# A change to a kernel

A Trainium2 kernel in raw Bass. Each change is traced through the code before it is run; then its result is given, and at the end why.

## The inputs

From the reference program:

~~~python
kernel_name = 'mk_perceiver_d2_seqx_r8_5a59be'
~~~

The reference program's inputs, by name, type and shape:

~~~text
x: float32 [16, 64, 256]
ctx_512: float32 [16, 1601, 64]
L0_xattn_Wq: float32 [2048, 256]
L0_xattn_w_kc_q: float32 [16, 128, 192]
L0_xattn_w_kc_kv: float32 [16, 128, 64]
L0_xattn_W_qr: float32 [16, 192, 64]
L0_xattn_W_kr: float32 [16, 64, 64]
L0_xattn_Wo: float32 [256, 2048]
L0_attn_W_q: float32 [256, 256]
L0_attn_W_k: float32 [256, 256]
L0_attn_W_v: float32 [256, 256]
L0_attn_W_o: float32 [256, 256]
L0_ffn_gate_w: float32 [16, 256]
L0_ffn_w_gate: float32 [16, 256, 176]
L0_ffn_w_up: float32 [16, 256, 176]
L0_ffn_w_down: float32 [16, 176, 256]
L0_ffn_sw_gate: float32 [256, 352]
L0_ffn_sw_up: float32 [256, 352]
L0_ffn_sw_down: float32 [352, 256]
L1_xattn_Wq: float32 [256, 256]
L1_xattn_Wkv_expand: float32 [512, 64]
L1_xattn_Wout: float32 [256, 256]
L1_attn_ln_w: float32 [256]
L1_attn_ln_b: float32 [256]
L1_attn_Wk: float32 [256, 256]
L1_attn_Wv: float32 [256, 256]
L1_attn_Wr: float32 [256, 256]
L1_attn_Wo: float32 [256, 256]
L1_attn_mix_k: float32 [256]
L1_attn_mix_v: float32 [256]
L1_attn_mix_r: float32 [256]
L1_attn_time_decay: float32 [256]
L1_attn_current_token_weight: float32 [256]
L1_ffn_gate_w: float32 [64, 256]
L1_ffn_gu_w: float32 [64, 128, 256]
L1_ffn_dp_w: float32 [64, 256, 64]
L1_ffn_sh_gate_w: float32 [64, 256]
L1_ffn_sh_up_w: float32 [64, 256]
L1_ffn_sh_down_w: float32 [256, 64]
L1_ffn_sh_gate1_w: float32 [1, 256]
~~~

## The kernel

This version passes the check below. Parts that the changes do not touch are left out, as marked.

~~~python
from contextlib import ExitStack
import concourse.bass as bass
from concourse import mybir
F32 = mybir.dt.float32
F32R = mybir.dt.float32r
BF16 = mybir.dt.bfloat16
ALU = mybir.AluOpType
ACT = mybir.ActivationFunctionType
AX = mybir.AxisListType
P = 128
BATCH, SEQ, HID = 16, 64, 256
TOK = BATCH * SEQ
TILES = TOK // P
HC = HID // P
BLK = 512
EPS = 1e-5
NEG = -1.0e30
HEADS = 16
KEYS, DC, DCQ, RR, DK = 1601, 64, 192, 64, 128
KT = -(-KEYS // P)
# ... lines 21 to 26 left out
DH = HID // HEADS
# ... lines 28 to 37 left out
def chain(eng, sem):
    n = [0]
    def link(ins):
        n[0] += 1
        ins.then_inc(sem, 1)
        eng.wait_ge(sem, n[0])
    return link
def layernorm(nc, sems, name, X, ident, outs, affine=None, s_affine=None, grow=None, loads=None, x_load=None):
    with ExitStack() as ctx:
        sb = lambda n, s, d=F32: ctx.enter_context(nc.sbuf_tensor(f"{name}_{n}", s, d))
        sem = lambda n: sems(f"{name}_{n}")
        xn = sb("xn", [P, TILES, HID])
        stats = sb("stats", [P, TILES, 6])
        mv = sb("mv", [P, TILES, 2])
        var, sd, r0, t0, rstd, again = (sb(n, [P, TILES]) for n in ("var", "sd", "r0", "t0", "rstd", "again"))
        psT = [ctx.enter_context(nc.psum_tensor(f"{name}_psT{i}", [P, BLK], F32)) for i in range(4)]
        s_dve, s_var, s_sd, s_xn, s_tr, s_hi, s_lo = (
            sem(n) for n in ("dve", "var", "sd", "xn", "tr", "hi", "lo"))
        with nc.Block() as block:
            @block.sync
            def _(sp):
                if loads is not None:
                    loads(sp)
# ... lines 61 to 63 left out
                def inverse_root(n, dst):
                    dve.wait_ge(s_sd, n + 1)
                    link(dve.reciprocal(r0[:, :], sd[:, :]))
                    link(dve.tensor_tensor(t0[:, :], r0[:, :], r0[:, :], ALU.mult))
                    link(dve.tensor_tensor(t0[:, :], t0[:, :], var[:, :], ALU.mult))
                    link(dve.tensor_scalar(t0[:, :], t0[:, :], -0.5, 1.5, ALU.mult, ALU.add))
                    link(dve.tensor_tensor(dst[:, :], r0[:, :], t0[:, :], ALU.mult))
# ... lines 71 to 110 left out
            def _(pe):
                for g in range(4):
                    c, half = g % 2, g // 2
                    for j in range(4):
                        t = 4 * half + j
                        if c == 0:
                            pe.wait_ge(s_xn, t + 1)
                        last = pe.transpose(psT[g][:, j * P:(j + 1) * P], xn[:, t, c * P:(c + 1) * P], ident[:, :])
                    last.then_inc(s_tr, 1)
# ... lines 120 to 161 left out
    sb = lambda n, s: ctx.enter_context(nc.sbuf_tensor("lw_" + n, s, F32))
# ... lines 163 to 172 left out
        sb = lambda n, s, d=F32: ctx.enter_context(nc.sbuf_tensor("lw_" + n, s, d))
        sem = lambda n: sems("lw_" + n)
# ... lines 175 to 183 left out
        s_t1, s_t1s, s_t2T, s_t2Ts, s_t2, s_t2s, s_mT, s_mTs, s_m, s_ms, s_v, s_vs = (
            sem(n) for n in ("t1", "t1s", "t2T", "t2Ts", "t2", "t2s", "mT", "mTs", "m", "ms", "v", "vs"))
# ... lines 186 to 263 left out
            def _(act):
                for i in range(4):
                    act.wait_ge(s_v, i + 1)
                    act.activation(V[:, 2 * i:2 * i + 2, :].rearrange("p j o -> p (j o)"),
                                   psB[i][:, :], ACT.Copy).then_inc(s_vs, 1)
            @block.sync
            def _(sp):
                sp.wait_ge(s_rope, 2)
                load_latents(sp, src, raw, s_raw, 1)
            @block.gpsimd
            def _(pool):
                for b in range(2):
                    for u in range(len(PIECES)):
                        rope(pool, b, b, u)
def latent_attention(nc, sems, X, xnT, ident, M, V, src, raw, s_raw, KV, rope, s_rope):
    with ExitStack() as ctx:
        sb = lambda n, s, d=F32: ctx.enter_context(nc.sbuf_tensor("la_" + n, s, d))
        sem = lambda n: sems("la_" + n)
# ... lines 282 to 306 left out
        QB = BODY * 2
# ... lines 308 to 408 left out
        with nc.Block() as block:
            @block.sync
            def _(sp):
                def turn(i, n):
                    for k in range(n):
                        sp.wait_ge(s_rope, (i * BODY + k + 2) * 2)
                        load_latents(sp, src, raw, s_raw, i * BODY + k + 2)
                with sp.Fori(0, TURNS - 1) as i:
                    turn(i, BODY)
                turn(TURNS - 1, BODY - 2)
# ... lines 419 to 446 left out
            def _(pe):
# ... lines 448 to 460 left out
                def step(i, qt, last):
# ... lines 462 to 471 left out
                    for n, (kind, slot, g) in enumerate(rounds_of(qt, last)):
                        bank = (psM, psE[2])[n]
# ... lines 474 to 496 left out
            def _(act):
                def misc(number, kind, slot, g, source):
# ... lines 499 to 506 left out
                    else:
                        for b in range(2):
                            for half in range(2):
                                view, bank = q_views(slot, g, half, b, source)
# ... lines 511 to 549 left out
            def _(dve):
# ... lines 551 to 557 left out
                def misc(number, kind, slot, g, source):
# ... lines 559 to 566 left out
                    else:
                        for b in range(2):
                            for half in range(2):
                                view, bank = q_views(slot, g, half, b, source)
# ... lines 571 to 573 left out
                def maxima(u, c0, c1):
# ... lines 575 to 632 left out
        s_o, s_x = sem("o"), sem("x")
        psO = [psS[0], psM]
        with nc.Block() as block:
            @block.tensor
            def _(pe):
                for t in range(TILES):
                    if t >= 2:
                        pe.wait_ge(s_x, t - 1)
                    for pj in range(8):
                        last = pe.matmul(psO[t % 2][:, 0:HID],
                                         ctx_all[:, pj, 2 * t:2 * t + 2, :].rearrange("p b s -> p (b s)"),
                                         V[:, pj, :], start=(pj == 0), stop=(pj == 7))
                    last.then_inc(s_o, 1)
            @block.vector
            def _(dve):
                for t in range(TILES):
                    dve.wait_ge(s_o, t + 1)
                    dve.tensor_tensor(X[:, t, :], X[:, t, :], psO[t % 2][:, 0:HID], ALU.add).then_inc(s_x, 1)
def head_attention(nc, sems, name, X, qin, ident, wq, s_w, mask_value, keys, values, out_w):
    shared = values is None
    with ExitStack() as ctx:
        sb = lambda n, s, d=F32: ctx.enter_context(nc.sbuf_tensor(f"{name}_{n}", s, d))
        sem = lambda n: sems(f"{name}_{n}")
# ... lines 656 to 658 left out
        scale = 1.0 / float(DH) ** 0.5
# ... lines 660 to 663 left out
        HPR = HPC // 2
# ... lines 665 to 689 left out
        s_pool, s_c2, s_z, s_p, s_pe, s_kb, s_kbp, s_s, s_dch, s_D, s_E, s_rs, s_En, s_free = (
            sem(n) for n in ("pool", "c2", "z", "p", "pe", "kb", "kbp", "s", "dch", "D", "E", "rs", "En", "free"))
        s_a, s_ae, s_b, s_be, s_o, s_oe, s_f, s_fe = (sem(n) for n in ("a", "ae", "b", "be", "o", "oe", "f", "fe"))
# ... lines 693 to 704 left out
        with nc.Block() as block:
            @block.gpsimd
            def _(pool):
# ... lines 708 to 750 left out
            def _(pe):
                n = 0
                def bank():
# ... lines 754 to 850 left out
                def scores(T):
# ... lines 852 to 859 left out
                    for c in range(HC):
                        for j in range(2):
                            rows, cols = slice(64 * j, 64 * j + 64), slice(c * HPR * SEQ, (c + 1) * HPR * SEQ)
# ... lines 863 to 884 left out
            def _(act):
# ... lines 886 to 907 left out
                def outputs(T, bank):
                    act.activation(oT[:, :, :].rearrange("p c t -> p (c t)"), bank[:, 0:HID], ACT.Copy).then_inc(s_oe, 1)
# ... lines 910 to 932 left out
            def _(dve):
# ... lines 934 to 963 left out
                def quotients(T):
                    dve.wait_ge(s_be, T + 1)
                    outs = psP[0][:, 0:PAIRS * VW].rearrange("p (j w) -> p j w", w=VW)
                    link(dve.reciprocal(rsx[:, :, :], outs[:, :, 2 * DH:VW]))
                    if T:
                        dve.wait_ge(s_D2, T)
                    dve.tensor_tensor(Os[:, :].rearrange("p (j a d) -> p j a d", j=PAIRS, a=2),
                                      outs[:, :, 0:2 * DH].rearrange("p j (a d) -> p j a d", a=2),
                                      rsx[:, :, :].unsqueeze(3).broadcast_to([P, PAIRS, 2, DH]),
                                      ALU.mult).then_inc(s_o, 1)
# ... lines 974 to 985 left out
                def inverse(T):
                    if T >= 2:
                        dve.wait_ge(s_En, T - 1)
                    dve.reciprocal(rs[T % 2][:, :], sm[:, :]).then_inc(s_rs, 1)
# ... lines 990 to 994 left out
                def residual(T):
                    dve.wait_ge(s_f, T + 1)
                    o = psP[0][:, 0:HID] if shared else psP[1][:, HID:2 * HID]
                    dve.tensor_tensor(X[:, T, :], X[:, T, :], o, ALU.add).then_inc(s_fe, 1)
# ... lines 999 to 1015 left out
def experts(nc, sems, name, X, ident, stream, router, cdram, E, K, NT, gated, out=None, s_out=None):
    with ExitStack() as ctx:
        sb = lambda n, s, d=F32: ctx.enter_context(nc.sbuf_tensor(f"{name}_{n}", s, d))
        sem = lambda n: sems(f"{name}_{n}")
        ps = lambda n: ctx.enter_context(nc.psum_tensor(f"{name}_{n}", [P, BLK], F32))
        EW = router.shape[-1]
# ... lines 1022 to 1034 left out
        xn = sb("xn", [P, TILES, HID])
        stats, mv = sb("stats", [P, TILES, 6]), sb("mv", [P, TILES, 2])
        var, sd, r0, t0, rstd = (sb(n, [P, TILES]) for n in ("var", "sd", "root", "newton", "rstd"))
# ... lines 1038 to 1041 left out
        rw = sb("rw", [P, HC, EW])
# ... lines 1043 to 1068 left out
        s_var, s_sd, s_xn, s_xt, s_xhi, s_xlo = (sem(n) for n in ("var", "sd", "xn", "xt", "xhi", "xlo"))
        LAST = NT - 1
        H = TILES // 2
# ... lines 1072 to 1079 left out
        with nc.Block() as block:
            @block.sync
            def _(sp):
# ... lines 1083 to 1087 left out
                def weights(j):
                    if j >= 4:
                        sp.wait_ge(s_h, 2 * j - 2)
                    for p0, p1, e in segments(j):
                        sp.dma_start(cw[j % 2][p0:p1, :], cdram[e:e + 1, :].broadcast_to([p1 - p0, TOK])
                                     ).then_inc(s_cw[j % 2], 16)
                for j in range(4):
                    load(j)
                for half in range(2):
                    sp.wait_ge(s_cte, half + 1)
                    tok = slice(half * BLK, half * BLK + BLK)
# ... lines 1099 to 1112 left out
            def _(pool):
# ... lines 1114 to 1142 left out
            def _(pe):
                def turned(half):
                    for c in range(HC):
                        for T in range(H * half, H * half + H):
                            if c == 0:
                                pe.wait_ge(s_xn, T + 1)
                            last = pe.transpose(acc[c][half][:, (T % H) * P:(T % H + 1) * P], xn[:, T, c * P:(c + 1) * P],
                                                ident[:, :])
                        last.then_inc(s_xt, 1)
# ... lines 1152 to 1182 left out
                def gate_or_up(o, slot, k, tok, signal):
                    for c in range(HC):
                        cols = slice((2 * k + c) * P, (2 * k + c + 1) * P)
# ... lines 1186 to 1188 left out
                def down(r_done, slot, blk, first, final):
                    cols = [slice(4 * P + oc * P, 5 * P + oc * P) for oc in range(HC)]
# ... lines 1191 to 1252 left out
            def _(act):
# ... lines 1254 to 1258 left out
                def spread(half):
                    act.wait_ge(s_var, half + 1)
                    act.activation(sd[:, H * half:H * half + H], var[:, H * half:H * half + H], ACT.Sqrt).then_inc(s_sd, 1)
                def high(half):
                    for c in range(HC):
                        act.wait_ge(s_xt, HC * half + c + 1)
                        act.activation(xhi[:, c, tokens(half)], acc[c][half][:, :], ACT.Copy).then_inc(s_xhi, 1)
                def logits_out(half):
                    act.wait_ge(s_lt, half + 1)
                    act.activation(LT[0:EW, tokens(half)], acc[0][half][0:EW, :], ACT.Copy).then_inc(s_lte, 1)
                def logits_in(half):
                    act.wait_ge(s_l, half + 1)
                    act.activation(L[:, H * half:H * half + H, :],
                                   acc[1][half][:, :].rearrange("p (t e) -> p t e", t=H)[:, :, 0:EW],
                                   ACT.Copy).then_inc(s_le, 1)
# ... lines 1274 to 1276 left out
                def high_product(j, blk):
# ... lines 1278 to 1281 left out
                    act.activation(hhi[blk][:, :], h[blk][:, :], ACT.Copy).then_inc(s_hhi, 1)
# ... lines 1283 to 1286 left out
                act.wait_ge(s_z, 1)
# ... lines 1288 to 1303 left out
                for half in range(2):
                    act.wait_ge(s_ct, half + 1)
                    act.activation(cT[0:ROWS, tokens(half)], acc[0][half][0:ROWS, :], ACT.Copy).then_inc(s_cte, 1)
# ... lines 1307 to 1319 left out
                for half in range(2):
                    act.wait_ge(s_d, 2 * NT - 1 + half)
                    act.activation(yT[:, 0, tokens(half)], acc[0][half][:, :], ACT.Copy).then_inc(s_ye, 1)
            @block.vector
            def _(dve):
                link = chain(dve, s_dch)
                def variances(half):
                    T = slice(H * half, H * half + H)
                    for n in range(H * half, H * half + H):
                        last = dve.bn_stats(stats[:, n, :], X[:, n, :])
                    link(last)
                    for n in range(H * half, H * half + H):
                        last = dve.bn_aggr(mv[:, n, :], stats[:, n, :])
                    link(last)
                    dve.tensor_scalar(var[:, T], mv[:, T, 1], EPS, None, ALU.add).then_inc(s_var, 1)
                def normalise(half):
                    T = slice(H * half, H * half + H)
                    dve.wait_ge(s_sd, half + 1)
                    link(dve.reciprocal(r0[:, T], sd[:, T]))
                    link(dve.tensor_tensor(t0[:, T], r0[:, T], r0[:, T], ALU.mult))
                    link(dve.tensor_tensor(t0[:, T], t0[:, T], var[:, T], ALU.mult))
                    link(dve.tensor_scalar(t0[:, T], t0[:, T], -0.5, 1.5, ALU.mult, ALU.add))
                    link(dve.tensor_tensor(rstd[:, T], r0[:, T], t0[:, T], ALU.mult))
                    for n in range(H * half, H * half + H):
                        dve.tensor_scalar(xn[:, n, :], X[:, n, :], mv[:, n, 0:1], rstd[:, n:n + 1],
                                          ALU.subtract, ALU.mult).then_inc(s_xn, 1)
                def low(half):
                    for c in range(HC):
                        dve.wait_ge(s_xhi, HC * half + c + 1)
                        dve.tensor_tensor(xlo[:, c, tokens(half)], acc[c][half][:, :],
                                          xhi[:, c, tokens(half)].bitcast(F32), ALU.subtract).then_inc(s_xlo, 1)
                flat = lambda x: x.rearrange("p t e -> p (t e)")
                def ahead(r):
                    dve.wait_ge(s_u, r + 1)
# ... lines 1354 to 1356 left out
                dve.wait_ge(s_r, 16)
                link(dve.tensor_copy(rhi[:, :, :], rw[:, :, :]))
                dve.tensor_tensor(rlo[:, :, :], rw[:, :, :], rhi[:, :, :].bitcast(F32), ALU.subtract).then_inc(s_rs, 1)
# ... lines 1360 to 1367 left out
                dve.wait_ge(s_z, 4 + (0 if gated else 1))
# ... lines 1369 to 1371 left out
                dve.tensor_tensor(ex[:, :, :], logits, wide(m8[:, :, 0:1]), ALU.subtract).then_inc(s_e, 1)
# ... lines 1373 to 1377 left out
                link(dve.tensor_tensor_scan(flat(cum[:, :, :]), flat(rst[:, :, :]), flat(eq[:, :, :]), 0.0, ALU.mult,
                                            ALU.add))
                link(dve.tensor_scalar(need[:, :], need[:, :], -1.0, float(K), ALU.mult, ALU.add))
                ahead(2)
                link(dve.tensor_tensor(cum[:, :, :], cum[:, :, :], need[:, :].unsqueeze(2).broadcast_to([P, TILES, E]),
                                       ALU.is_le))
                link(dve.tensor_tensor(eq[:, :, :], eq[:, :, :], cum[:, :, :], ALU.mult))
                link(dve.tensor_tensor(gt[:, :, :], gt[:, :, :], eq[:, :, :], ALU.add))
# ... lines 1386 to 1388 left out
                link(dve.tensor_reduce(ssum[:, :], ex[:, :, :], AX.X, ALU.add))
                link(dve.reciprocal(rsum[:, :], ssum[:, :]))
                ahead(4)
                last = dve.tensor_tensor(cmb[:, :, 0:E], ex[:, :, :], rsum[:, :].unsqueeze(2).broadcast_to([P, TILES, E]),
                                         ALU.mult)
                if gated:
                    link(dve.tensor_scalar(sg[:, :], sg[:, :], 1.0, None, ALU.add))
                    last = dve.reciprocal(cmb[:, :, E], sg[:, :])
# ... lines 1397 to 1407 left out
                    if r >= 2:
                        dve.wait_ge(s_hlo, r - 1)
                    dve.tensor_tensor(h[blk][:, :], hp[r][:, :], share_of, ALU.mult).then_inc(s_h, 1)
                def tile(j, slot, pair, third):
                    dve.wait_ge(s_cw[pair], 16 * (j - pair))
                    for blk in range(2):
                        r = 2 * j + blk
                        dve.wait_ge(s_u, r + 1)
                        dve.tensor_tensor(t[blk][:, :], psU[blk][:, :], cw[pair][:, tokens(blk)], ALU.mult).then_inc(s_t, 1)
                        dve.wait_ge(s_t, r + 1)
                        dve.wait_ge(s_a, r + 1)
                        dve.wait_ge(s_hlo, r - 1)
                        dve.tensor_tensor(h[blk][:, :], t[blk][:, :], psG[blk][:, :], ALU.mult).then_inc(s_h, 1)
                tiles(dve, tile)
                for half in range(2):
                    dve.wait_ge(s_d, 2 * NT - 1 + half)
                    dve.tensor_copy(yT[:, 1, tokens(half)], acc[1][half][:, :]).then_inc(s_yv, 1)
                    for n, bank in enumerate((psG[half], psU[half])):
                        T = H * half + 2 * n
                        dve.wait_ge(s_tr, 2 * half + n + 1)
# ... lines 1428 to 1580 stand in the diff
        sem = lambda n: nc.alloc_semaphore(n)
        sems = Semaphores(nc)
        X = sb("X", [P, TILES, HID])
        ident = sb("ident", [P, P])
        s_x = [sem(f"x_in{k}") for k in range(2)]
        s_const, s_out = sem("const"), sem("out")
        x_view = src["x"].rearrange("(t p) h -> p t h", p=P)
        with ExitStack() as ctx:
            s1 = lambda n, s, d=F32: ctx.enter_context(nc.sbuf_tensor(n, s, d))
            xnT = s1("xnT", [P, HC, TOK])
            M = s1("M", [P, HC, HEADS, DC])
            V = s1("V", [P, 8, HID])
            table = s1("rope_table", [P, KT, 2 * DC])
            raw = s1("raw", [P, KT, 2 * DC])
            KV = [s1(f"KV{i}", [P, KT + 1, DC]) for i in range(4)]
            s_raw = sems("raw")
            s_tab = sems("rope_tables")
            rope, s_rope = make_rope(nc, sems, ctx, raw, s_raw, table, KV)
            with ExitStack() as wctx:
                w = latent_weight_buffers(nc, wctx)
                s_w = {n: sems("w_" + n) for n in w}
                with nc.Block() as block:
                    @block.gpsimd
                    def _(pool):
                        pool.memset(ident[:, :], 0.0).then_inc(s_const, 1)
                        pool.wait_ge(s_const, 1)
                        pool.affine_select(out=ident[:, :], in_=ident[:, :], compare_op=ALU.not_equal, fill=1.0,
                                           base=0, pattern=[[-1, P]], channel_multiplier=1)
                        pool.memset(raw[:, KT - 1, :], 0.0)
                        for t in KV:
                            pool.memset(t[:, KT, :], 0.0)
                    @block.sync
                    def _(sp):
                        for k in range(2):
                            sp.dma_start(X[:, 4 * k:4 * k + 4, :], x_view[:, 4 * k:4 * k + 4, :]).then_inc(s_x[k], 16)
                def loads(sp):
                    for n in ("wqrT", "wkrT"):
                        sp.dma_start(w[n][:], src[n]).then_inc(s_w[n], 16)
                    sp.dma_start(table[:], src["rope_table"]).then_inc(s_tab, 16)
                    load_latents(sp, src, raw, s_raw, 0)
                    for n in ("wkcqT", "wq", "wkckv", "woT"):
                        sp.dma_start(w[n][:], src[n]).then_inc(s_w[n], 16)
                    sp.wait_ge(s_tab, 16)
                layernorm(nc, sems, "ln0", X, ident, (xnT,), loads=loads, x_load=s_x)
                latent_weights(nc, sems, ident, M, V, w, s_w, src, raw, s_raw, rope, s_rope)
            latent_attention(nc, sems, X, xnT, ident, M, V, src, raw, s_raw, KV, rope, s_rope)
            sems.recycle()
        with ExitStack() as ctx:
            s2 = lambda n, s, d=F32: ctx.enter_context(nc.sbuf_tensor(n, s, d))
            xnT = s2("a0_xnT", [P, HC, TOK])
            w = {n: s2(n, [P, HC, HID]) for n in ("a0_wq", "a0_wk", "a0_wv", "a0_wo")}
            s_w = {n: sems("w_" + n) for n in w}
            def loads(sp):
                for n in w:
                    sp.dma_start(w[n][:], src[n]).then_inc(s_w[n], 16)
            layernorm(nc, sems, "ln1", X, ident, (xnT,), loads=loads)
            head_attention(nc, sems, "a0", X, xnT, ident, w["a0_wq"], list(s_w.values()), -1.0e9,
                           (w["a0_wk"], xnT, w["a0_wv"]), None, w["a0_wo"])
        with ExitStack() as ctx:
            experts(nc, sems, "f0", X, ident, src["f0_stream"], src["f0_router"], cdram[0], 16, 4, 25, False)
            sems.recycle()
        with ExitStack() as ctx:
            s4 = lambda n, s, d=F32: ctx.enter_context(nc.sbuf_tensor(n, s, d))
            xnT = s4("x1_xnT", [P, HC, TOK])
            w = {n: s4(n, [P, HC, HID]) for n in ("x1_wq", "x1_wo")}
            w.update({n: s4(n, [DC, HID]) for n in ("x1_wk", "x1_wv")})
            w["x1_lat"] = s4("x1_lat", [DC, TOK])
            s_w = {n: sems("w_" + n) for n in w}
            def loads(sp):
                for n in w:
                    sp.dma_start(w[n][:], src[n]).then_inc(s_w[n], 16)
            layernorm(nc, sems, "ln3", X, ident, (xnT,), loads=loads)
            head_attention(nc, sems, "x1", X, xnT, ident, w["x1_wq"], list(s_w.values()), NEG,
# ... lines 1654 to 1675 stand in the diff
    import numpy as np
    f = np.float32
    inv = (f(1.0) / np.power(f(10000.0), (np.arange(0, DC, 2, dtype=f) / f(DC)).astype(f)).astype(f)).astype(f)
    angle = (np.arange(KEYS, dtype=f)[:, None] * inv[None, :]).astype(f).astype(np.float64)
    sin = np.repeat(np.sin(angle), 2, axis=-1)
    cos = np.repeat(np.cos(angle), 2, axis=-1)
    sin[:, :DC // 2] *= -1
    tiles = []
    for t in (cos, sin):
        full = np.zeros((KT * P, DC), f)
        full[:KEYS] = t
        tiles.append(np.ascontiguousarray(full.reshape(KT, P, DC).transpose(1, 0, 2)))
    return tiles
def kernel(**inputs):
    import numpy as np
    import concourse.bacc as bacc
    from concourse.bass_utils import run_bass_kernel_spmd
    a = {k: np.asarray(v) for k, v in inputs.items()}
    arrays = layouts(a)
    nc = bacc.Bacc("TRN2", target_bir_lowering=False, num_devices=1)
    arrays = {k: np.ascontiguousarray(v) for k, v in arrays.items()}
    src = {k: nc.dram_tensor("in_" + k, v.shape, mybir.dt.from_np(v.dtype), kind="ExternalInput").ap()
           for k, v in arrays.items()}
    out = nc.dram_tensor("out", (TOK, HID), F32, kind="ExternalOutput").ap()
    cdram = [nc.dram_tensor(n, (e, TOK), F32, kind="Internal").ap() for n, e in (("f0_combine", 17), ("f1_combine", 65))]
    perceiver(nc, src, out, cdram)
    r = run_bass_kernel_spmd(nc, [{"in_" + k: v for k, v in arrays.items()}], core_ids=[0])
    return r.results[0]["out"].reshape(BATCH, SEQ, HID)
def layouts(a):
    import numpy as np
    swapped = np.concatenate([a["ctx_512"][..., DC // 2:], a["ctx_512"][..., :DC // 2]], axis=-1)
    d = {"x": a["x"].reshape(TOK, HID), "ctx": np.concatenate([a["ctx_512"], swapped], axis=-1),
# ... lines 1708 to 1720 left out
    d["x1_lat"] = a["ctx_512"][:, :SEQ].transpose(2, 0, 1).reshape(DC, TOK)
    for n, k in (("k", "Wk"), ("v", "Wv"), ("r", "Wr"), ("o", "Wo")):
        d["tm_w" + n] = by_chunk(a["L1_attn_" + k].T)
    names = ("ln_w", "ln_b", "mix_k", "mix_v", "mix_r", "time_decay", "current_token_weight")
    d["tm_cols"] = np.stack([a["L1_attn_" + n].reshape(HC, P).T for n in names], axis=1)
    def stream(gate, up, down, NT):
        f = np.float32
        s = np.zeros((NT, P, 6 * P), f)
        H = gate.shape[1]
        pad = lambda m, ax: np.pad(m, [(0, NT * P - H if i == ax else 0) for i in range(2)])
# ... lines 1731 to 1734 left out
    E, I, NT = 16, 176, 25
# ... lines 1736 to 1740 left out
    E, I, NT = 64, 64, 33
# ... lines 1742 to 1750 left out
~~~

## The check

Each version is built for the chip and then run in the instruction-level simulator with its race detector on. The run must end, and the outputs must be finite and agree with the reference within bounds. A version can fail by a data race, a semaphore race, a deadlock, NaN or inf, wrong values, a read of memory that it has not written, or a refusal by the build. The simulator fills memory that was never written with NaN and refuses most reads of bytes that still belong to an earlier tile. The race detector takes semaphore waits and drains, with what follows from them, as order. Queue order serves between TensorE's matmuls and transposes, except in the row-tile case below; on another engine it does not order a compute instruction's write after an earlier compute instruction's read, whatever the distance. It also counts as data races, when nothing orders them, two engines on one PSUM bank and 32-partition quadrant, reads included; two matmuls from different row tiles of one tiling mode into one bank and quadrant; and two Pool instructions in which different Q7 cores both read or both write the same 16 partitions, the cores being counted from each operand's start partition. A wait on an engine's compute instruction covers its earlier compute instructions. Most reads of SBUF or PSUM bytes last written under another tensor's name are refused, padding included.

## Change 1, to the kernel above

~~~diff
--- before.py
+++ after.py
@@ -1428,153 +1428,291 @@
                         dve.tensor_tensor(X[:, T:T + 2, :].rearrange("p t d -> p (t d)"),
                                           X[:, T:T + 2, :].rearrange("p t d -> p (t d)"), bank[:, :],
                                           ALU.add).then_inc(s_x, 1)
-def time_mix(nc, sems, X, xT, w, cols, s_w, grow):
+def time_mix(nc, sems, X, ident, w, s_w, cols, s_cols, loads):
     with ExitStack() as ctx:
         sb = lambda n, s, d=F32: ctx.enter_context(nc.sbuf_tensor("tm_" + n, s, d))
         sem = lambda n: sems("tm_" + n)
         full = [P, HC, TOK]
-        sx, dx = sb("sx", full), sb("dx", full)
-        mixed = [sb("xk", full), sb("xv", full), sb("xr", full)]
-        k, v, r = sb("k", full), sb("v", full), sb("r", full)
-        dec = sb("dec", full)
+        NB = BATCH // 2
+        H = TILES // 2
+        xn = sb("xn", [P, TILES, HID])
+        stats, mv = sb("stats", [P, TILES, 6]), sb("mv", [P, TILES, 2])
+        var, sd, r0, t0, rstd, again = (sb(n, [P, TILES]) for n in ("var", "sd", "root", "newton", "rstd", "again"))
+        grow = sb("grow", [P, 2, TILES])
+        xT = sb("xT", [P, HC, BATCH, SEQ + 1])
+        mixer = sb("mixer", [P, 3, 2, HC])
+        wm = [[sb(f"w{m}{k}", [P, HC, HID]) for k in range(2)] for m in range(3)]
+        dec = sb("dec", [P, HC, BLK])
         norm, u = sb("norm", full), sb("u", full)
         shift = sb("shift", [P, 4, HC])
         num, den = sb("num", [P, HC, TOK + 1]), sb("den", [P, HC, TOK + 1])
-        A, B, kv, cv = (sb(n, full) for n in ("A", "B", "kv", "cv"))
+        A, B, kv, cv, inv, newton = (sb(n, full) for n in ("A", "B", "kv", "cv", "inv", "nw"))
         ep, ec, ed, ek = (sb(n, full) for n in ("ep", "ec", "ed", "ek"))
-        rwkv = sb("rwkv", full)
-        bank = [ctx.enter_context(nc.psum_tensor(f"tm_ps{i}", [P, BLK], F32)) for i in range(8)]
-        (s_dch, s_ach, s_mix, s_pr, s_ev, s_pd, s_shift, s_dec, s_start, s_u, s_exp, s_kv, s_cv, s_B, s_rw, s_o, s_x, s_z) = (
-            sem(n) for n in ("dch", "ach", "mix", "pr", "ev", "pd", "shift", "dec", "start", "u", "exp", "kv", "cv", "B",
-                             "rw", "o", "x", "z"))
-        s_grow = sem("grow")
-        starts = lambda x, c: x[:, c, :].rearrange("p (b t) -> p b t", t=SEQ)[:, :, 0:1]
-        rest = lambda x, c: x[:, c, :].rearrange("p (b t) -> p b t", t=SEQ)[:, :, 1:SEQ]
-        before = lambda x, c: x[:, c, :].rearrange("p (b t) -> p b t", t=SEQ)[:, :, 0:SEQ - 1]
+        r, rwkv = sb("r", full), sb("rwkv", full)
+        kr = [[ctx.enter_context(nc.psum_tensor(f"tm_kr{b}{c}", [P, BLK], F32)) for c in range(HC)] for b in range(2)]
+        vs = [[ctx.enter_context(nc.psum_tensor(f"tm_vs{b}{c}", [P, BLK], F32)) for c in range(HC)] for b in range(2)]
+        (s_dch, s_ach, s_pch, s_var, s_sd, s_xn, s_xt, s_xa, s_xd, s_pad, s_mixed, s_pd, s_dec, s_zero, s_grow, s_k, s_v, s_r,
+         s_sig, s_u, s_exp, s_B, s_cv, s_inv, s_rw, s_o, s_x) = (
+            sem(n) for n in ("dch", "ach", "pch", "var", "sd", "xn", "xt", "xa", "xd", "pad", "mixed", "pd", "dec", "zero",
+                             "grow", "k", "v", "r", "sig", "u", "exp", "B", "cv", "inv", "rw", "o", "x"))
+        s_num, s_den, s_A, s_kv, s_ln = (sem(n) for n in ("num", "den", "A", "kv", "ln"))
+        UNITS = [(b, c) for b in range(2) for c in range(HC)]
+        tok = lambda b: slice(b * BLK, b * BLK + BLK)
+        prev = lambda b: slice(b * BLK, b * BLK + BLK)
+        nxt = lambda b: slice(b * BLK + 1, b * BLK + BLK + 1)
+        by_batch = lambda x: x.rearrange("p (b t) -> p b t", t=SEQ)
+        half_x = lambda b, c, back: xT[:, c, NB * b:NB * b + NB, 1 - back:SEQ + 1 - back]
         with nc.Block() as block:
+            @block.sync
+            def _(sp):
+                loads(sp)
             @block.tensor
             def _(pe):
-                for g in range(12):
-                    m, oc, blk = g // 4, g // 2 % 2, g % 2
-                    if g % 4 == 0:
-                        pe.wait_ge(s_w[m], 16)
-                        pe.wait_ge(s_mix, 2 * m + 2)
-                    if g >= 8:
-                        pe.wait_ge(s_ev, g - 7)
-                    for ic in range(HC):
-                        last = pe.matmul(bank[g % 8][:, :], w[m][:, ic, oc * P:(oc + 1) * P],
-                                         mixed[m][:, ic, blk * BLK:(blk + 1) * BLK], start=(ic == 0), stop=(ic == HC - 1))
-                    last.then_inc(s_pr, 1)
-                pe.wait_ge(s_w[3], 16)
-                pe.wait_ge(s_ev, 12)
-                for c in range(HC):
-                    for T in range(TILES):
-                        if T % 4 == 0:
-                            pe.wait_ge(s_rw, 2 * c + T // 4 + 1)
-                        last = pe.matmul(bank[T][:, 0:HID], rwkv[:, c, T * P:(T + 1) * P], w[3][:, c, :],
-                                         start=(c == 0), stop=(c == HC - 1))
+                def turned(b):
+                    for c in range(HC):
+                        for j in range(H):
+                            if c == 0:
+                                pe.wait_ge(s_xn, H * b + j + 1)
+                            last = pe.transpose(vs[b][c][:, j * P:(j + 1) * P], xn[:, H * b + j, c * P:(c + 1) * P],
+                                                ident[:, :])
+                        last.then_inc(s_xt, 1)
+                def project(m, b, c, bank, signal):
+                    n = 0
+                    for back in range(2):
+                        for ic in range(HC):
+                            last = pe.matmul(by_batch(bank[:, :]), wm[m][back][:, ic, c * P:(c + 1) * P], half_x(b, ic, back),
+                                             start=(n == 0), stop=(n == 3))
+                            n += 1
+                    last.then_inc(signal, 1)
+                def outputs(b, c, banks):
+                    pe.wait_ge(s_rw, 2 * b + c + 1)
+                    for n in range(2):
+                        for j in range(2):
+                            T = H * b + 2 * n + j
+                            last = pe.matmul(banks[n][:, j * HID:(j + 1) * HID], rwkv[:, c, T * P:(T + 1) * P], w[3][:, c, :],
+                                             start=(c == 0), stop=(c == HC - 1))
                         if c == HC - 1:
                             last.then_inc(s_o, 1)
+                turned(0)
+                turned(1)
+                pe.wait_ge(s_mixed, 4)
+                pe.wait_ge(s_pad, 1)
+                pe.wait_ge(s_xa, 2)
+                for c in range(HC):
+                    project(0, 0, c, kr[0][c], s_k)
+                pe.wait_ge(s_xa, 3)
+                pe.wait_ge(s_xd, 1)
+                for c in range(HC):
+                    pe.wait_ge(s_mixed, 8)
+                    project(1, 0, c, vs[0][c], s_v)
+                    pe.wait_ge(s_mixed, 12)
+                    pe.wait_ge(s_u, c + 1)
+                    project(2, 0, c, kr[0][c], s_r)
+                for c in range(HC):
+                    project(0, 1, c, kr[1][c], s_k)
+                project(1, 1, 0, vs[1][0], s_v)
+                pe.wait_ge(s_cv, 2)
+                outputs(0, 0, vs[0])
+                outputs(0, 1, vs[0])
+                pe.wait_ge(s_u, 3)
+                project(2, 1, 0, kr[1][0], s_r)
+                project(1, 1, 1, vs[1][1], s_v)
+                pe.wait_ge(s_u, 4)
+                project(2, 1, 1, kr[1][1], s_r)
+                pe.wait_ge(s_sig, 2)
+                outputs(1, 0, kr[0])
+                outputs(1, 1, kr[0])
             @block.scalar
             def _(act):
                 link = chain(act, s_ach)
+                def roots(b):
+                    T = slice(H * b, H * b + H)
+                    for n in range(2):
+                        act.wait_ge(s_var, 2 * b + n + 1)
+                        act.activation(sd[:, T], var[:, T], ACT.Sqrt).then_inc(s_sd, 1)
+                def token_rows(b, c):
+                    act.wait_ge(s_xt, 2 * b + c + 1)
+                    act.activation(half_x(b, c, 0), by_batch(vs[b][c][:, :]), ACT.Identity, scale=cols["ln_w"][:, c:c + 1],
+                                   bias=cols["ln_b"][:, c:c + 1]).then_inc(s_xa, 1)
+                def weights(n, pair, x, y):
+                    b, c = UNITS[n]
+                    t = tok(b)
+                    act.activation(x[:, c, t], u[:, c, t], ACT.Relu, bias=shift[:, 2 * pair, c:c + 1])
+                    link(act.activation(y[:, c, t], u[:, c, t], ACT.Relu, scale=-1.0, bias=shift[:, 2 * pair + 1, c:c + 1]))
+                    act.activation(x[:, c, t], x[:, c, t], ACT.Exp, scale=-1.0).then_inc(s_exp, 1)
+                    act.activation(y[:, c, t], y[:, c, t], ACT.Exp, scale=-1.0).then_inc(s_exp, 1)
+                def both_weights(n):
+                    act.wait_ge(s_u, n + 1)
+                    weights(n, 0, ed, ek)
+                    weights(n, 1, ep, ec)
+                def inverse(n):
+                    b, c = UNITS[n]
+                    act.wait_ge(s_B, n + 1)
+                    act.activation(inv[:, c, tok(b)], B[:, c, tok(b)], ACT.Ln).then_inc(s_ln, 1)
+                    act.wait_ge(s_ln, n + 1)
+                    act.activation(inv[:, c, tok(b)], inv[:, c, tok(b)], ACT.Exp, scale=-1.0).then_inc(s_inv, 1)
+                def receptance(n):
+                    b, c = UNITS[n]
+                    act.wait_ge(s_r, n + 1)
+                    act.activation(r[:, c, tok(b)], kr[b][c][:, :], ACT.Sigmoid).then_inc(s_sig, 1)
+                roots(0)
+                act.wait_ge(s_cols, 16)
+                for c in range(HC):
+                    token_rows(0, c)
+                roots(1)
                 act.activation(shift[:, 0, :], cols["time_decay"][:, :], ACT.Exp).then_inc(s_pd, 1)
-                act.wait_ge(s_shift, 1)
-                for c in range(HC):
-                    act.activation(dec[:, c, :], xT[:, c, :], ACT.Identity, scale=0.0,
-                                   bias=shift[:, 1, c:c + 1]).then_inc(s_dec, 1)
-                def projected(groups):
-                    for g in groups:
-                        m, oc, blk = g // 4, g // 2 % 2, g % 2
-                        act.wait_ge(s_pr, g + 1)
-                        act.activation((k, v, r)[m][:, oc, blk * BLK:(blk + 1) * BLK], bank[g % 8][:, :],
-                                       ACT.Copy if m < 2 else ACT.Sigmoid).then_inc(s_ev, 1)
-                def weights(c, pair, x, y):
-                    act.activation(x[:, c, :], u[:, c, :], ACT.Relu, bias=shift[:, 2 * pair, c:c + 1])
-                    link(act.activation(y[:, c, :], u[:, c, :], ACT.Relu, scale=-1.0,
-                                        bias=shift[:, 2 * pair + 1, c:c + 1]))
-                    act.activation(x[:, c, :], x[:, c, :], ACT.Exp, scale=-1.0).then_inc(s_exp, 1)
-                    act.activation(y[:, c, :], y[:, c, :], ACT.Exp, scale=-1.0).then_inc(s_exp, 1)
-                projected(range(4))
-                for c in range(HC):
-                    projected(range(4 + 2 * c, 6 + 2 * c))
-                    act.wait_ge(s_u, c + 1)
-                    weights(c, 0, ed, ek)
-                    weights(c, 1, ep, ec)
-                projected(range(8, 12))
+                token_rows(1, 0)
+                act.wait_ge(s_dec, 1)
+                both_weights(0)
+                both_weights(1)
+                inverse(0)
+                receptance(0)
+                receptance(1)
+                inverse(1)
+                both_weights(2)
+                both_weights(3)
+                inverse(2)
+                receptance(2)
+                receptance(3)
+                inverse(3)
             @block.gpsimd
             def _(pool):
+                link = chain(pool, s_pch)
                 for x in (num, den):
-                    pool.memset(x[:, :, 0:1], 0.0).then_inc(s_z, 1)
+                    pool.memset(x[:, :, 0:1], 0.0).then_inc(s_zero, 1)
                 for c in range(HC):
-                    pool.memset(starts(u, c), -NEG).then_inc(s_z, 1)
-                for c in range(HC):
-                    pool.wait_ge(s_dec, c + 1)
-                    pool.memset(starts(dec, c), NEG).then_inc(s_start, 1)
+                    pool.memset(by_batch(u[:, c, :])[:, :, 0:1], -NEG).then_inc(s_zero, 1)
+                pool.memset(xT[:, :, :, 0:1], 0.0).then_inc(s_pad, 1)
+                pool.wait_ge(s_cols, 16)
+                for m, n in enumerate(("mix_k", "mix_v", "mix_r")):
+                    pool.tensor_copy(mixer[:, m, 0, :], cols[n])
+                    last = pool.tensor_scalar(mixer[:, m, 1, :], cols[n], -1.0, 1.0, ALU.mult, ALU.add)
+                link(last)
+                for m in range(3):
+                    pool.wait_ge(s_w[m], 16)
+                    for back in range(2):
+                        for ic in range(HC):
+                            pool.tensor_scalar(wm[m][back][:, ic, :], w[m][:, ic, :], mixer[:, m, back, ic:ic + 1], None,
+                                               ALU.mult).then_inc(s_mixed, 1)
+                    if m == 1:
+                        pool.wait_ge(s_pd, 1)
+                        pool.tensor_copy(shift[:, 2, :], cols["current_token_weight"])
+                        pool.tensor_scalar(shift[:, 3, :], cols["current_token_weight"], -1.0, None, ALU.mult)
+                        link(pool.tensor_scalar(shift[:, 1, :], shift[:, 0, :], -1.0, None, ALU.mult))
+                        link(pool.tensor_copy(dec[:, :, :], shift[:, 1, :].unsqueeze(2).broadcast_to([P, HC, BLK])))
+                        pool.memset(dec[:, :, :].rearrange("p c (b t) -> p c b t", t=SEQ)[:, :, :, 0:1],
+                                    NEG).then_inc(s_dec, 1)
+                pool.wait_ge(s_xn, TILES)
                 for T in range(TILES):
                     pool.tensor_scalar(X[:, T, :], X[:, T, :], grow[:, 0, T:T + 1], grow[:, 1, T:T + 1],
                                        ALU.mult, ALU.add).then_inc(s_grow, 1)
-                pool.wait_ge(s_B, 1)
-                pool.wait_ge(s_ev, 8)
-                pool.wait_ge(s_exp, 6)
-                pool.tensor_tensor(kv[:, 1, :], ek[:, 1, :], v[:, 1, :], ALU.mult).then_inc(s_kv, 1)
-                pool.wait_ge(s_exp, 8)
-                pool.tensor_tensor(cv[:, 1, :], ec[:, 1, :], v[:, 1, :], ALU.mult).then_inc(s_cv, 1)
             @block.vector
             def _(dve):
                 link = chain(dve, s_dch)
-                for c in range(HC):
-                    dve.memset(starts(sx, c), 0.0)
-                    last = dve.tensor_copy(rest(sx, c), before(xT, c))
-                link(last)
-                link(dve.tensor_tensor(dx[:, :, :], xT[:, :, :], sx[:, :, :], ALU.subtract))
-                def mix(m):
-                    col = cols[("mix_k", "mix_v", "mix_r")[m]]
-                    for c in range(HC):
-                        dve.scalar_tensor_tensor(mixed[m][:, c, :], dx[:, c, :], col[:, c:c + 1], sx[:, c, :],
-                                                 ALU.mult, ALU.add).then_inc(s_mix, 1)
-                mix(0)
-                dve.wait_ge(s_pd, 1)
-                dve.tensor_scalar(shift[:, 1, :], shift[:, 0, :], -1.0, None, ALU.mult)
-                dve.tensor_copy(shift[:, 2, :], cols["current_token_weight"])
-                dve.tensor_scalar(shift[:, 3, :], cols["current_token_weight"], -1.0, None, ALU.mult).then_inc(s_shift, 1)
-                mix(1)
-                dve.wait_ge(s_z, 4)
-                for c in range(HC):
-                    dve.wait_ge(s_ev, 2 * c + 2)
-                    dve.wait_ge(s_start, c + 1)
-                    link(dve.tensor_tensor_scan(norm[:, c, :], dec[:, c, :], k[:, c, :], NEG, ALU.add, ALU.max))
-                    dve.tensor_tensor(rest(u, c), rest(k, c), before(norm, c), ALU.subtract).then_inc(s_u, 1)
-                mix(2)
-                for c in range(HC):
-                    dve.wait_ge(s_exp, 4 * c + 2)
-                    link(dve.tensor_tensor_scan(den[:, c, 1:TOK + 1], ed[:, c, :], ek[:, c, :], 0.0, ALU.mult, ALU.add))
-                    if c == 0:
-                        dve.wait_ge(s_ev, 6)
-                        link(dve.tensor_tensor(kv[:, c, :], ek[:, c, :], v[:, c, :], ALU.mult))
-                    else:
-                        dve.wait_ge(s_kv, 1)
-                    link(dve.tensor_tensor_scan(num[:, c, 1:TOK + 1], ed[:, c, :], kv[:, c, :], 0.0, ALU.mult, ALU.add))
-                    dve.wait_ge(s_exp, 4 * c + 4)
-                    link(dve.tensor_tensor(B[:, c, :], ep[:, c, :], den[:, c, 0:TOK], ALU.mult))
-                    if c == 0:
-                        link(dve.tensor_tensor(cv[:, c, :], ec[:, c, :], v[:, c, :], ALU.mult))
-                    else:
-                        dve.wait_ge(s_cv, 1)
-                    link(dve.tensor_tensor(A[:, c, :], ep[:, c, :], num[:, c, 0:TOK], ALU.mult))
-                    link(dve.tensor_tensor(A[:, c, :], A[:, c, :], cv[:, c, :], ALU.add))
-                    dve.tensor_tensor(B[:, c, :], B[:, c, :], ec[:, c, :], ALU.add).then_inc(s_B, 1)
-                    dve.wait_ge(s_B, c + 1)
-                    for blk in range(2):
-                        tok = slice(blk * BLK, blk * BLK + BLK)
-                        link(dve.reciprocal(B[:, c, tok], B[:, c, tok]))
-                        link(dve.tensor_tensor(A[:, c, tok], A[:, c, tok], B[:, c, tok], ALU.mult))
-                        dve.wait_ge(s_ev, 12)
-                        dve.tensor_tensor(rwkv[:, c, tok], A[:, c, tok], r[:, c, tok], ALU.mult).then_inc(s_rw, 1)
-                dve.wait_ge(s_grow, TILES)
-                for T in range(TILES):
-                    dve.wait_ge(s_o, T + 1)
-                    dve.tensor_tensor(X[:, T, :], X[:, T, :], bank[T][:, 0:HID], ALU.add).then_inc(s_x, 1)
+                def variances(b):
+                    T = slice(H * b, H * b + H)
+                    for n in range(H * b, H * b + H):
+                        last = dve.bn_stats(stats[:, n, :], X[:, n, :])
+                    link(last)
+                    for n in range(H * b, H * b + H):
+                        last = dve.bn_aggr(mv[:, n, :], stats[:, n, :])
+                    link(last)
+                    dve.tensor_scalar(var[:, T], mv[:, T, 1], EPS, None, ALU.add).then_inc(s_var, 1)
+                def inverse_root(n, T, dst):
+                    dve.wait_ge(s_sd, n + 1)
+                    link(dve.reciprocal(r0[:, T], sd[:, T]))
+                    link(dve.tensor_tensor(t0[:, T], r0[:, T], r0[:, T], ALU.mult))
+                    link(dve.tensor_tensor(t0[:, T], t0[:, T], var[:, T], ALU.mult))
+                    link(dve.tensor_scalar(t0[:, T], t0[:, T], -0.5, 1.5, ALU.mult, ALU.add))
+                    link(dve.tensor_tensor(dst[:, T], r0[:, T], t0[:, T], ALU.mult))
+                def normalise(b):
+                    T = slice(H * b, H * b + H)
+                    inverse_root(2 * b, T, rstd)
+                    link(dve.tensor_tensor(var[:, T], rstd[:, T], rstd[:, T], ALU.mult))
+                    link(dve.tensor_tensor(var[:, T], var[:, T], mv[:, T, 1], ALU.mult))
+                    dve.tensor_scalar(var[:, T], var[:, T], EPS, None, ALU.add).then_inc(s_var, 1)
+                    dve.tensor_scalar(grow[:, 0, T], rstd[:, T], 1.0, None, ALU.add)
+                    dve.scalar_tensor_tensor(grow[:, 1, T], mv[:, T, 0], -1.0, rstd[:, T], ALU.mult, ALU.mult)
+                    dve.wait_ge(s_var, 2 * b + 2)
+                    inverse_root(2 * b + 1, T, again)
+                    link(dve.tensor_tensor(rstd[:, T], rstd[:, T], again[:, T], ALU.mult))
+                    for n in range(H * b, H * b + H):
+                        dve.tensor_scalar(xn[:, n, :], X[:, n, :], mv[:, n, 0:1], rstd[:, n:n + 1],
+                                          ALU.subtract, ALU.mult).then_inc(s_xn, 1)
+                def maxima(n):
+                    b, c = UNITS[n]
+                    dve.wait_ge(s_k, n + 1)
+                    link(dve.tensor_tensor_scan(norm[:, c, tok(b)], dec[:, c, :], kr[b][c][:, :], NEG, ALU.add, ALU.max))
+                    dve.tensor_tensor(by_batch(u[:, c, tok(b)])[:, :, 1:SEQ], by_batch(kr[b][c][:, :])[:, :, 1:SEQ],
+                                      by_batch(norm[:, c, tok(b)])[:, :, 0:SEQ - 1], ALU.subtract).then_inc(s_u, 1)
+                def denominators(n):
+                    b, c = UNITS[n]
+                    t = tok(b)
+                    dve.wait_ge(s_exp, 4 * n + 2)
+                    dve.tensor_tensor_scan(den[:, c, nxt(b)], ed[:, c, t], ek[:, c, t], 0.0, ALU.mult,
+                                           ALU.add).then_inc(s_den, 1)
+                    dve.wait_ge(s_v, n + 1)
+                    dve.tensor_tensor(kv[:, c, t], ek[:, c, t], vs[b][c][:, :], ALU.mult).then_inc(s_kv, 1)
+                    dve.wait_ge(s_exp, 4 * n + 4)
+                    dve.wait_ge(s_den, n + 1)
+                    link(dve.tensor_tensor(B[:, c, t], ep[:, c, t], den[:, c, prev(b)], ALU.mult))
+                    dve.tensor_tensor(B[:, c, t], B[:, c, t], ec[:, c, t], ALU.add).then_inc(s_B, 1)
+                def numerators(n):
+                    b, c = UNITS[n]
+                    t = tok(b)
+                    dve.wait_ge(s_kv, n + 1)
+                    dve.tensor_tensor_scan(num[:, c, nxt(b)], ed[:, c, t], kv[:, c, t], 0.0, ALU.mult,
+                                           ALU.add).then_inc(s_num, 1)
+                    dve.tensor_tensor(cv[:, c, t], ec[:, c, t], vs[b][c][:, :], ALU.mult).then_inc(s_cv, 1)
+                    dve.wait_ge(s_num, n + 1)
+                    dve.tensor_tensor(A[:, c, t], ep[:, c, t], num[:, c, prev(b)], ALU.mult).then_inc(s_A, 1)
+                    dve.wait_ge(s_cv, n + 1)
+                    dve.wait_ge(s_A, n + 1)
+                    link(dve.tensor_tensor(A[:, c, t], A[:, c, t], cv[:, c, t], ALU.add))
+                def quotients(n):
+                    b, c = UNITS[n]
+                    t = tok(b)
+                    dve.wait_ge(s_inv, n + 1)
+                    link(dve.tensor_tensor(newton[:, c, t], B[:, c, t], inv[:, c, t], ALU.mult))
+                    link(dve.scalar_tensor_tensor(newton[:, c, t], newton[:, c, t], 2.0, inv[:, c, t], ALU.subtract, ALU.mult))
+                    link(dve.tensor_tensor(A[:, c, t], A[:, c, t], newton[:, c, t], ALU.mult))
+                    dve.wait_ge(s_sig, n + 1)
+                    dve.scalar_tensor_tensor(rwkv[:, c, t], A[:, c, t], -1.0, r[:, c, t], ALU.mult,
+                                             ALU.mult).then_inc(s_rw, 1)
+                def residual(b, banks):
+                    for n in range(2):
+                        T = H * b + 2 * n
+                        dve.wait_ge(s_o, 2 * b + n + 1)
+                        dve.tensor_tensor(X[:, T:T + 2, :].rearrange("p t d -> p (t d)"),
+                                          X[:, T:T + 2, :].rearrange("p t d -> p (t d)"), banks[n][:, :],
+                                          ALU.add).then_inc(s_x, 1)
+                variances(0)
+                normalise(0)
+                variances(1)
+                normalise(1)
+                dve.wait_ge(s_cols, 16)
+                dve.wait_ge(s_xt, 4)
+                dve.tensor_scalar(half_x(1, 1, 0), by_batch(vs[1][1][:, :]), cols["ln_w"][:, 1:2], cols["ln_b"][:, 1:2],
+                                  ALU.mult, ALU.add).then_inc(s_xd, 1)
+                dve.wait_ge(s_dec, 1)
+                dve.wait_ge(s_zero, 4)
+                maxima(0)
+                maxima(1)
+                for n in range(2):
+                    denominators(n)
+                    numerators(n)
+                    if n == 1:
+                        maxima(2)
+                    quotients(n)
+                maxima(3)
+                for n in range(2, 4):
+                    denominators(n)
+                    numerators(n)
+                    if n == 2:
+                        dve.wait_ge(s_grow, TILES)
+                        residual(0, vs[0])
+                    quotients(n)
+                residual(1, kr[0])
 def perceiver(nc, src, out, cdram):
     with ExitStack() as top:
         sb = lambda n, s, d=F32: top.enter_context(nc.sbuf_tensor(n, s, d))
@@ -1654,22 +1792,18 @@
                            (w["x1_wk"], w["x1_lat"], w["x1_wv"]), "latent", w["x1_wo"])
         with ExitStack() as ctx:
             s5 = lambda n, s, d=F32: ctx.enter_context(nc.sbuf_tensor(n, s, d))
-            xT = s5("tm_xT", [P, HC, TOK])
             w = [s5(f"tm_w{n}", [P, HC, HID]) for n in "kvro"]
-            cols = s5("tm_cols", [P, 7, HC])
-            grow = s5("tm_grow", [P, 2, TILES])
+            table = s5("tm_cols", [P, 7, HC])
             names = ("ln_w", "ln_b", "mix_k", "mix_v", "mix_r", "time_decay", "current_token_weight")
-            col = {n: cols[:, i, :] for i, n in enumerate(names)}
+            cols = {n: table[:, i, :] for i, n in enumerate(names)}
             s_w = [sems(f"tm_w{n}_in") for n in "kvro"]
             s_cols = sems("tm_cols_in")
             def loads(sp):
-                sp.dma_start(cols[:], src["tm_cols"]).then_inc(s_cols, 16)
+                sp.dma_start(table[:], src["tm_cols"]).then_inc(s_cols, 16)
                 for n, t, s in zip("kvro", w, s_w):
                     sp.dma_start(t[:], src["tm_w" + n]).then_inc(s, 16)
-                sp.wait_ge(s_cols, 16)
-            layernorm(nc, sems, "ln4", X, ident, (xT,), affine=(col["ln_w"], col["ln_b"]), s_affine=s_cols, grow=grow,
-                      loads=loads)
-            time_mix(nc, sems, X, xT, w, col, s_w, grow)
+                sp.wait_ge(s_w[3], 16)
+            time_mix(nc, sems, X, ident, w, s_w, cols, s_cols, loads)
         with ExitStack() as ctx:
             experts(nc, sems, "f1", X, ident, src["f1_stream"], src["f1_router"], cdram[1], 64, 8, 33, True, out, s_out)
 def rope_tables():
~~~

### Trace

1. Hunks in order.
   - `time_mix` is rewritten. It now does the layernorm itself (`xn`, `stats`, `mv`, `var`, `sd`, `grow`) and uses a padded `xT` [P,2,16,65]. Pre-mixed weights `wm` are built on Pool, and work goes by four `UNITS` (b,c).
   - PSUM is now `kr[2][2]` and `vs[2][2]`, eight tensors of [P,512] fp32, in place of `bank[8]`.
   - About thirty semaphores are used, among them `s_xa`, `s_xd`, `s_mixed`, `s_u`, `s_B`, `s_cv`, `s_inv`, `s_sig`, `s_rw` and `s_o`.
   - In `perceiver`, the `layernorm` "ln4" call and its `xT` and `grow` go. `cols` now comes from `table`, and `loads` ends with `sp.wait_ge(s_w[3], 16)`.

2. Space. A `full` tensor is 8 KiB per partition. `norm` and `u` take 16 KiB, `num` and `den` just over 16, the six from `A` to `newton` 48, the four weights `ep`..`ek` 32, and `r` and `rwkv` 16. `xn` takes 8, `xT` 8.1, `wm` 12, `dec` 4, `w` 8, `X` 8. The total is near 177 KiB against about 208 usable. PSUM holds eight tensors of one 2 KiB bank each, exactly eight banks.

3. Layernorm counts. For b=0, `variances` raises `s_var` to 1 and ACT's first root raises `s_sd` to 1. `inverse_root(0)` passes, `s_var` becomes 2, the second root gives `s_sd` 2, and `inverse_root(1)` passes. For b=1 the values are 3 and 4. Does the rewrite of `rstd` race with the unlinked `grow` reads of it? The links of the second `inverse_root` stand after those reads, and a wait on a later instruction covers them. It closes.

4. Is all of `xT` written before the projections? Columns 1..64 of each batch come from `token_rows(0,0)`, `(0,1)`, `(1,0)` (`s_xa` 1..3) and from the DVE write (`s_xd` 1), which waits `s_xt` 4. Column 0 comes from Pool under `s_pad`. PE waits `s_xa` 2 and `s_pad` before b=0, then `s_xa` 3 and `s_xd` 1. The moving view `half_x(b, ic, back)` spans columns 0..63 or 1..64 of eight batches, inside the row of 65.

5. Weights. Pool raises `s_mixed` to 4, 8 and 12. PE waits for each before m = 0, 1 and 2. `mixer` is covered by `link(last)`. `shift` rows 1 to 3 and `dec` end at `s_dec`, for which both ACT and DVE wait. All Pool operands are in SBUF.

6. Bank reuse.
   - `project(2,0,c,kr[0][c])` overwrites keys. `maxima(c)` reads them in the scan and the subtraction, and `s_u >= c+1` orders both.
   - `vs[0][c]` after the transposes is guarded by `s_xa`; `vs[1][1]` is guarded by `s_xd`.
   - `outputs(0,*,vs[0])` waits `s_cv` 2, which follows DVE's kv and cv reads.
   - `outputs(1,*,kr[0])` waits `s_sig` 2, after both sigmoid reads.
   - `project(2,1,c,kr[1][c])` waits `s_u` 3 or 4. No bank conflict is seen.

7. Is there a waiting cycle? ACT does weights 0 and 1, needing `s_u` 1 and 2, and DVE runs `maxima(0)` and `maxima(1)` first. `inverse(0)` needs `s_B` 1, from `denominators(0)`; that needs `s_exp` 4 and `s_v` 1, both available. `quotients(0)` needs `s_inv` 1 and `s_sig` 1, and PE gives `s_r` 1 after `s_u` 1. At n=1, `maxima(2)` needs `s_k` 3, issued before PE's `s_cv` wait. `quotients(1)` gives `s_rw` 2, which lets `outputs(0,1)` through. `maxima(3)` gives `s_u` 4 for ACT's weights 3. `residual(0)` needs `s_o` 2, already issued. The last `s_rw` is 4, then `s_o` is 4. No cycle.

8. Numbers. The starts of `u` hold 1e30, so `ed` and `ep` become exp(-huge) = 0 there and the scans reset. `B` is a sum in which one weight is 1 or more generally positive, so `Ln` is finite. The Newton value is negative and the factor -1.0 in `rwkv` restores the sign. In-place updates of `A`, `B`, `newton` and `inv` each have a link or a wait before them.

9. Accumulation in `outputs`. The old code gave each token tile its own bank: `bank[T][:, 0:HID]`. The new code writes `banks[n][:, j * HID:(j + 1) * HID]` with `start=(c == 0)`. For b=0, n=0, c=0:
   - j=0 writes `vs[0][0]` columns 0..255 with start, and their bits are set.
   - j=1 writes columns 256..511 of the same bank with start. The Trainium skill's PSUM page states that such a start clears the written bits of the whole 2 KiB bank on the quadrants written, so bits 0..255 clear and 256..511 are set.

   Does anything set columns 0..255 again before c=1? `outputs(0, 1, vs[0])` follows directly, and nothing between touches the bank. At c=1, j=0 has no start and finds clear bits, so it overwrites and the c=0 product is lost. At c=1, j=1 finds set bits and adds correctly.

10. Extent. The same happens at n=1 (`vs[0][1]`) and for b=1 in `kr[0][0]` and `kr[0][1]`. Token tiles T = 0, 2, 4, 6 receive only the second 128 channels of the contraction over 256. `residual` adds all 512 columns into `X`, so half the tokens carry a finite but truncated time-mix output. The following `experts` stage routes on that `X`, which can spread the error. The PSUM page says this raises no error and yields wrong numbers.

11. Weighing. Ordering, banks, space and first writes all close. The overwriting in `outputs` happens on every schedule, since TensorE writes land in issue order. The forecast is finite, wrong values. The remaining doubt is only whether the lost half is small enough for the bounds, which is unlikely for a plain projection output.

Verdict before the run: it gives wrong values (chance of passing: 5 in 100).

### Result

The version failed with a data race.

~~~text
RaceCondition: Single-core race (core 0)
READ(tm_wo) without proper synchronization with prior op WRITE(tm_wo) that updates tm_wo_in to 16, but this READ only waited on tm_wo_in >= 0 since its last clear or decrement (416 increments before that are not counted). The prior op is SDMA packets on HWDGE queue of SP (qSPDynamicHW) engines 0,1,2,3,4,5,6,7,8,9,10,11,12,13,14,15 (#128 on engine 0).
Prior Instruction I-11511 :  SP DMACopy out=[dt.float32@tm_wo_set:[[512, 128], [1, 512]]] in=[dt.float32@in_tm_wo_set:[[512, 128], [1, 512]]] queue=qSPDynamicHW mode=Copy oob_is_err=True cce_op=AluOpType.bypass single_packet=False ant_dge_precooked=True  update:S[tm_wo_in]+=16
Current Instruction I-11588 :  PE Matmult wait:S[tm_rw]>=1 out=[dt.float32@tm_vs00_set:[[512, 128], [1, 256]]] in=[dt.float32@tm_wo_set:[[512, 128], [1, 256]], dt.float32@tm_rwkv_set:[[2048, 128], [1, 128]]] start_tensor_calc=True stop_tensor_calc=False tile_size=(128, 128) tile_position=(0, 0) 
~~~

## Trying a fix

The message says that a PE matmul into `tm_vs00` reads `tm_wo` having waited only for `tm_wo_in` >= 0, while the SP load raises it to 16; the 416 is earlier history. `outputs` reads `w[3][:, c, :]` after `s_cv` and `s_rw` alone. Pool waits for `s_w[0]` to `s_w[2]`; only SP waits for `s_w[3]`, inside the same block, which orders nothing on PE. The rewrite dropped the old `pe.wait_ge(s_w[3], 16)`. PE needs it once before the first `outputs`. Step 9 found a second fault in that function: the start at j=1 clears the bits of j=0's half-finished sum. Each token tile must finish both c before the next start in its bank, which completed data survives.

~~~diff
--- before.py
+++ after.py
@@ -1485,13 +1485,13 @@
                             n += 1
                     last.then_inc(signal, 1)
-                def outputs(b, c, banks):
-                    pe.wait_ge(s_rw, 2 * b + c + 1)
+                def outputs(b, banks):
+                    pe.wait_ge(s_rw, 2 * b + 2)
                     for n in range(2):
                         for j in range(2):
                             T = H * b + 2 * n + j
-                            last = pe.matmul(banks[n][:, j * HID:(j + 1) * HID], rwkv[:, c, T * P:(T + 1) * P], w[3][:, c, :],
-                                             start=(c == 0), stop=(c == HC - 1))
-                        if c == HC - 1:
-                            last.then_inc(s_o, 1)
+                            for c in range(HC):
+                                last = pe.matmul(banks[n][:, j * HID:(j + 1) * HID], rwkv[:, c, T * P:(T + 1) * P],
+                                                 w[3][:, c, :], start=(c == 0), stop=(c == HC - 1))
+                        last.then_inc(s_o, 1)
                 turned(0)
                 turned(1)
@@ -1512,7 +1512,7 @@
                     project(0, 1, c, kr[1][c], s_k)
                 project(1, 1, 0, vs[1][0], s_v)
+                pe.wait_ge(s_w[3], 16)
                 pe.wait_ge(s_cv, 2)
-                outputs(0, 0, vs[0])
-                outputs(0, 1, vs[0])
+                outputs(0, vs[0])
                 pe.wait_ge(s_u, 3)
                 project(2, 1, 0, kr[1][0], s_r)
@@ -1521,6 +1521,5 @@
                 project(2, 1, 1, kr[1][1], s_r)
                 pe.wait_ge(s_sig, 2)
-                outputs(1, 0, kr[0])
-                outputs(1, 1, kr[0])
+                outputs(1, kr[0])
             @block.scalar
             def _(act):
~~~

The new wait orders every PE read of `tm_wo` after its load, which depends on nothing in the block. `outputs` still raises `s_o` once per bank, to 2 and then 4. Its waits for `s_rw` 2 and 4 close no cycle, since no quotient needs the outputs of its own half. No space is added. What remains is a numerical miss, perhaps in the Ln and Exp inverse or the grow term, or a race the first stop hid; both look unlikely. Chance of passing: 88 in 100.

The patched version passed the check.

The run confirms that the new wait and the reordered sums together satisfy the check; neither was tested alone, and the patched version was not run on a chip. The patch cures both faults. It gives up the c = 0 products that could be issued before `s_rw` reached 2 or 4. Keeping the old order of c and starting only at c = 0, j = 0 of each bank would also keep the sums on a chip, by the PSUM page: the j = 1 product would find clear bits and overwrite. That form was not run.

## Why change 1 failed

A read of DMA-loaded bytes needs that DMA's completion to be known to the reading engine, as by a wait on its completion semaphore which reaches that engine. The rule comes from the message and from the Trainium skill's DMA page, by which the full 16 means that all data has landed. Before the change, `pe.wait_ge(s_w[3], 16)` stood ahead of the output matmuls.

So a chip lacks the order too. The load is issued at the block's start and read late, so stale bytes look unlikely in practice; not run.

The trace in hindsight. The verdict expected a failure, but of another kind: wrong values, not a data race. Step 1 recorded that `loads` "ends with `sp.wait_ge(s_w[3], 16)`", but no later step asked whom that wait orders. Step 5 checked the weights only through Pool's `s_mixed`, for m = 0 to 2. Steps 6, 7 and 9 traced the banks and counts of `outputs`, not its operand `w[3][:, c, :]`. Step 11's "Ordering, banks, space and first writes all close" was therefore false. The removed pair `pe.wait_ge(s_w[3], 16)` / `pe.wait_ge(s_ev, 12)` is printed in the diff, and the new PE block holds no `s_w` wait at all.

Steps 9 and 10 describe a real second fault by the PSUM page. The race stopped the run first, and the patched version mends both at once, so the effect of the lost sums was never run alone.

To carry over. When a rewrite removes a block, list each DMA-loaded operand that the new instructions read, and find a wait on its own semaphore that reaches the reading engine. A wait on the issuing SP queue does not order PE unless something carries it there.
